# A change to a kernel

A Trainium2 kernel in raw Bass. Each change is traced through the code before it is run; then its result is given, and at the end why.

## The inputs

From the reference program:

~~~python
kernel_name = 'mk_hybrid_d1_jaxref_r8_7be352'
~~~

The reference program's inputs, by name, type and shape:

~~~text
L0_attn_a_x: float32 [2, 512, 256]
L0_attn_a_qkv: float32 [256, 768]
L0_attn_a_o_proj: float32 [256, 256]
L0_attn_a_gamma: float32 [256]
L0_attn_a_beta: float32 [256]
L0_attn_b_D_param: float32 [256]
L0_attn_b_log_dt: float32 [256]
L0_attn_b_A_real_log: float32 [256, 8]
L0_attn_b_A_imag: float32 [256, 8]
L0_attn_b_C_re: float32 [256, 8]
L0_attn_b_C_im: float32 [256, 8]
L0_ffn_gate_w: float32 [256, 768]
L0_ffn_up_w: float32 [256, 768]
L0_ffn_down_w: float32 [768, 256]
L0_ffn_gate_scale: float32 [768]
L0_ffn_up_scale: float32 [768]
L0_ffn_down_scale: float32 [256]
~~~

## The kernel

This version passes the check below. Parts that the changes do not touch are left out, as marked.

~~~python
from contextlib import ExitStack
import numpy as np
import concourse.bass as bass
from concourse import mybir
F32 = mybir.dt.float32
F16 = mybir.dt.float16
BF16 = mybir.dt.bfloat16
U32 = mybir.dt.uint32
I32 = mybir.dt.int32
ALU = mybir.AluOpType
ACT = mybir.ActivationFunctionType
AX_X = mybir.AxisListType.X
P = 128
EPS = 1e-5
MASKED = -3.0e38
WARM_UP = 14
WARM_BETWEEN = 8
ROUND = 1.5 * 2.0**23
FP8_LARGEST = 464.0
LOG2E = float(np.float32(np.log2(np.e)))
LN2_HI = 0.693145751953125
LN2_LO = float(np.log(2.0) - LN2_HI)
TWO_PI = [6.28125, 0.0019340515136718750, float(2 * np.pi - 6.28125 - 0.0019340515136718750)]
PI_BELOW = float(np.nextafter(np.float32(np.pi), np.float32(0)))
def hybrid_layer(nc, x, qkv, o_proj, gamma, beta, d_param, log_dt, a_real_log, a_imag, c_re, c_im,
                 gate_w, up_w, down_w, gate_scale, up_scale, down_scale, out):
    B, S, H = x.shape
    KEY = qkv.shape[1] // 3
    I = gate_w.shape[1]
    N = a_imag.shape[1]
    T = S // P
    C = H // P
    M = I // P
    K = B * T
    HN = C * N
    assert KEY == H and C == 2 and T == 4 and B == 2 and H * 2 == 512
    ctx = ExitStack()
    with ctx:
        def sb(name, shape, dt=F32):
            return ctx.enter_context(nc.sbuf_tensor(name, shape, dt))
        def sem(name):
            return ctx.enter_context(nc.semaphore(name))
# ... lines 43 to 73 left out
        largest = sb("largest", [P, 4])
        beyond = sb("beyond", [P, 4])
        down_scale_all = sb("down_scale_all", [P, H])
        ident = sb("ident", [P, P])
        ident16 = sb("ident16", [P, P], BF16)
# ... lines 79 to 83 left out
        param_rows = sb("param_rows", [4 * C, P])
        params = sb("params", [P, 4 * C])
        gammas, betas, log_dts, d_params = (params[:, C * n:C * n + C] for n in range(4))
        scale_rows = sb("scale_rows", [2 * M, P])
        scales = sb("scales", [P, 2 * M])
        gate_scales, up_scales = scales[:, 0:M], scales[:, M:2 * M]
        stats = sb("stats", [P, 4, K, 6])
        mean_var = sb("mean_var", [P, 4, K, 2])
        var_eps = sb("var_eps", [P, 5, K])
        rstd = sb("rstd", [P, 5, K])
        one_rstd = sb("one_rstd", [P, K])
        std = sb("std", [P, K])
        mean_rstd = sb("mean_rstd", [P, 4, K])
        neg_mean_rstd = sb("neg_mean_rstd", [P, 4, K])
        neg_x_plus = sb("neg_x_plus", [P, K])
        bound = sb("bound", [P, 8, M])
        up_scales_fit = sb("up_scales_fit", [P, M])
        h_head = sb("h_head", [P, C, S], F16)
        h_tail = sb("h_tail", [P, C, S], F16)
        silu_table = sb("silu_table", [P, 1])
        gated = sb("gated", [P, 2, S])
        FUSED = 4
        fused = sb("fused", [P, FUSED, S])
        f_head = sb("f_head", [P, M, S], F16)
        f_tail = sb("f_tail", [P, M, S], F16)
        s4d_in = sb("s4d_in", [P, 4, HN])
        e_in = sb("e_in", [P, HN + C])
        s4d = sb("s4d", [P, 40, HN + C])
        two_k = sb("two_k", [P, HN + C], I32)
        taps = sb("taps", [P, 2, C])
        taps_all = sb("taps_all", [P, 2, H])
        x_lag = sb("x_lag", [P, T, H])
        psum = ctx.enter_context(nc.psum_tensor("psum", [P, 8, 512], F32))
        x_loaded = [sem(f"x_loaded{n}") for n in range(K // 2)]
        q_loaded, k_loaded, v_loaded, wo_loaded = sem("q_loaded"), sem("k_loaded"), sem("v_loaded"), sem("wo_loaded")
        params_loaded, scales_loaded = sem("params_loaded"), sem("scales_loaded")
        a_loaded, c_loaded = sem("a_loaded"), sem("c_loaded")
        angle_ready, omega_loaded = sem("angle_ready"), sem("omega_loaded")
        w_loaded = [sem("gate_loaded"), sem("up_loaded"), sem("down_loaded")]
        down_scale_loaded = sem("down_scale_loaded")
        taps_spread, taps_loaded, out_stored = sem("taps_spread"), sem("taps_loaded"), sem("out_stored")
        pool_step = sem("pool_step")
        ident_ready, consts_ready = sem("ident_ready"), sem("consts_ready")
        params_turned, params_ready = sem("params_turned"), sem("params_ready")
        scales_turned, scales_ready = sem("scales_turned"), sem("scales_ready")
        dve_step = sem("dve_step")
        stats_ready = [sem(f"stats_ready{n}") for n in range(4)]
        rstd_ready = [sem(f"rstd_ready{n}") for n in range(4)]
        shift_ready = [sem(f"shift_ready{n}") for n in range(4)]
        std_ready, z2_ready, mean_back = sem("std_ready"), sem("z2_ready"), sem("mean_back")
        z_ready, z_by_act, z_turned = sem("z_ready"), sem("z_by_act"), sem("z_turned")
        xn_by_act, xn_by_dve = sem("xn_by_act"), sem("xn_by_dve")
        w_turned_pe, w_turned_ready = sem("w_turned_pe"), sem("w_turned_ready")
        wqk_made, wvo_made, wqk_ready, wvo_ready = sem("wqk_made"), sem("wvo_made"), sem("wqk_ready"), sem("wvo_ready")
        g_made, g_by_act, g_by_dve = sem("g_made"), sem("g_by_act"), sem("g_by_dve")
        v_made, v_by_act, v_by_dve = sem("v_made"), sem("v_by_act"), sem("v_by_dve")
        x_plus_ready = sem("x_plus_ready")
        scores_made, max_ready, probs_ready = sem("scores_made"), sem("max_ready"), sem("probs_ready")
        probs_turned, probs_cols_ready = sem("probs_turned"), sem("probs_cols_ready")
        attn_made, x1_ready = sem("attn_made"), sem("x1_ready")
        squares_ready, norms_made, norms_read = sem("squares_ready"), sem("norms_made"), sem("norms_read")
        x_plus_scales_ready = sem("x_plus_scales_ready")
        beyond_ready, beyond_summed, beyond_read = sem("beyond_ready"), sem("beyond_summed"), sem("beyond_read")
        fit_ready, bound_squared, bound_ready = sem("fit_ready"), sem("bound_squared"), sem("bound_ready")
        grid_ready, gate_up_ready, down_ready = sem("grid_ready"), sem("gate_up_ready"), sem("down_ready")
        down_rounded = sem("down_rounded")
        h_ready = [sem("h_first_ready"), sem("h_second_ready")]
        h_turned, h_head_ready, h_tail_ready = sem("h_turned"), sem("h_head_ready"), sem("h_tail_ready")
        gate_made, up_made, gated_ready = sem("gate_made"), sem("up_made"), sem("gated_ready")
        fused_ready, f_head_ready = sem("fused_ready"), sem("f_head_ready")
        f_tail_by_pool, f_tail_by_dve = sem("f_tail_by_pool"), sem("f_tail_by_dve")
        down_made, down_read = sem("down_made"), sem("down_read")
        x2_ready, x3_ready, lag_ready, x4_by_pool, x4_by_dve = sem("x2_ready"), sem("x3_ready"), sem("lag_ready"), sem("x4_by_pool"), sem("x4_by_dve")
        tanh_in, tanh_out, trig_in, trig_out, magnitude_ready, taps_ready = sem("tanh_in"), sem("tanh_out"), sem("trig_in"), sem("trig_out"), sem("magnitude_ready"), sem("taps_ready")
        POOL_TAILS = [(1, 3, 4), (1, 2, 4), (1, 2, 4), (1, 3, 4)]
        DVE_TAILS = [tuple(m for m in range(M) if m not in tiles) for tiles in POOL_TAILS]
        BANK_WT, BANK_WQK, BANK_WVO, BANK_PARAMS, BANK_SCALES, BANK_NORMS = [4, 5, 3], 2, 3, 7, 4, 5
        BANK_Z = [[0, 1], [4, 5]]
        BANK_G = [[6, 7], [0, 1]]
        BANK_V = [[2, 3], [4, 5]]
        BANK_S, BANK_PT, BANK_O = [6, 7], [2, 3], [0, 1]
        raws = (gate_raw, up_raw, down_raw)
        I_ALL = slice(0, C * I)
        def flat(tensor):
            return tensor[:].rearrange("p c n -> p (c n)")
        lifted = (flat(x2)[:, I_ALL], flat(scaled_down)[:, I_ALL], flat(down_raw))
        BANK_H, BANK_GATE, BANK_UP, BANK_DOWN = [4, 5], [6, 2], [7, 3], [0, 1]
        x_tiles = x.rearrange("b (t p) h -> p (b t) h", p=P)
        out_tiles = out.rearrange("b (t p) h -> p (b t) h", p=P)
        tile_of = [(b, t) for b in range(B) for t in range(T)]
        BANK_LAST = BANK_DOWN + BANK_H
        def down_columns(n, t):
            if n == 2 * B - 1:
                return psum[:, BANK_LAST[t], 0:H]
            return psum[:, BANK_DOWN[t // 2], H * (t % 2):H * (t % 2) + H]
        HALVES = (slice(0, S // 2), slice(S // 2, S))
        def parts_of(n, m):
            return enumerate(HALVES) if n == 2 * B - 1 and m == M - 1 else [(0, slice(0, S))]
        block = ctx.enter_context(nc.Block())
        @block.sync
        def _(sp):
            def load_x(n):
                sp.dma_start(x_in[:, 2 * n:2 * n + 2, :], x_tiles[:, 2 * n:2 * n + 2, :]).then_inc(x_loaded[n], 16)
            def load_chunks(to, array, loaded):
                sp.dma_start(to, array.rearrange("(c p) n -> p c n", p=P)).then_inc(loaded, 16)
            def load_rows(to, vectors, loaded):
                at = 0
                for vector in vectors:
                    n = vector.shape[0] // P
                    sp.dma_start(to[at:at + n, :], vector.rearrange("(m p) -> m p", p=P)).then_inc(loaded, 16)
                    at += n
# ... lines 195 to 206 left out
            load_chunks(down_raw[:], down_w, w_loaded[2])
            sp.dma_start(down_scale_all[:], down_scale.partition_broadcast(P)).then_inc(down_scale_loaded, 16)
            def store(tiles):
                sp.dma_start(out_tiles[:, tiles, :], x4[:, tiles, :]).then_inc(out_stored, 16)
# ... lines 211 to 220 left out
        def _(pool):
            count = [0]
            def step(ins):
                count[0] += 1
                ins.then_inc(pool_step, 1)
                pool.wait_ge(pool_step, count[0])
            step(pool.memset(ident[:], 0.0))
            pool.affine_select(out=ident[:], in_=ident[:], compare_op=ALU.not_equal, fill=1.0, base=0,
                               pattern=[[-1, P]], channel_multiplier=1).then_inc(ident_ready, 1)
            step(pool.memset(neg_half[:], -0.5))
            def load_s4d(n, array, loaded):
                pool.dma_start(s4d_in[:, n, :].rearrange("p (c n) -> p c n", c=C),
                               array.rearrange("(c p) n -> p c n", p=P)).then_inc(loaded, 16)
            def inverse_std(n, k, count=1, twice=False, negative_mean=False, with_std=False):
                pool.wait_ge(stats_ready[n], k + count)
                factor, eps = (1.0 + EPS, EPS * EPS) if twice else (1.0, EPS)
                mark(pool.tensor_scalar(var_eps[:, n, k:k + count], mean_var[:, n, k:k + count, 1], factor, eps, ALU.mult, ALU.add))
                if negative_mean:
                    mark(pool.tensor_scalar(mean_rstd[:, n, k:k + count], mean_var[:, n, k:k + count, 0], -1.0, 1.0,
                                            ALU.mult, ALU.mult))
                settle()
# ... lines 242 to 251 left out
            def mark(ins):
                count[0] += 1
                ins.then_inc(pool_step, 1)
            def settle():
                pool.wait_ge(pool_step, count[0])
            at = lambda n: s4d[:, n, 0:HN]
            omega, cr, ci, decay = s4d_in[:, 1, :], s4d_in[:, 2, :], s4d_in[:, 3, :], at(7)
            def product(n, left, right, op=ALU.mult):
                mark(pool.tensor_tensor(at(n), left, right, op))
# ... lines 261 to 302 left out
            def taps_end():
                parts = [s4d[:, n, 0:HN].rearrange("p (c n) -> p c n", c=C) for n in (33, 37)]
                width = N
                while width > 1:
                    width //= 2
                    for part in parts:
                        mark(pool.tensor_tensor(part[:, :, 0:width], part[:, :, 0:width], part[:, :, width:2 * width], ALU.add))
                    settle()
                mark(pool.tensor_scalar(s4d[:, 38, 0:C], parts[0][:, :, 0], 2.0, 1.0, ALU.mult, ALU.mult))
                settle()
                pool.tensor_tensor(taps[:, 0, :], s4d[:, 38, 0:C], d_params, ALU.add)
                pool.tensor_scalar(taps[:, 1, :], parts[1][:, :, 0], 2.0, 1.0, ALU.mult, ALU.mult).then_inc(taps_ready, 1)
            def constants():
                load_s4d(2, c_re, c_loaded)
                load_s4d(3, c_im, c_loaded)
                pool.memset(pos_half[:], 0.5)
                pool.memset(ones16[:], 1.0)
                pool.memset(ones[:], 1.0)
                step(pool.memset(mask[:], 0.0))
                pool.affine_select(out=mask[:], in_=mask[:], compare_op=ALU.is_ge, fill=MASKED, base=0,
                                   pattern=[[-1, P]], channel_multiplier=1)
                pool.tensor_copy(ident16[:], ident[:]).then_inc(consts_ready, 1)
            def x_plus_scales():
                step(pool.tensor_scalar(var_eps[:, 4, :], mean_var[:, 0, :, 1], EPS, 1.0, ALU.add, ALU.mult))
                step(pool.tensor_tensor(rstd[:, 4, :], var_eps[:, 4, :], neg_half[:], ALU.pow))
                pool.tensor_scalar(one_rstd[:], rstd[:, 4, :], 1.0, 1.0, ALU.add, ALU.mult)
                step(pool.tensor_tensor(mean_rstd[:, 0, :], mean_var[:, 0, :, 0], rstd[:, 4, :], ALU.mult))
                pool.tensor_scalar(neg_x_plus[:], mean_rstd[:, 0, :], -1.0, 1.0, ALU.mult,
                                   ALU.mult).then_inc(x_plus_scales_ready, 1)
            pieces = [slice(S * n, S * n + S) for n in range(C * I // S)]
            def round_weight(w, rounded, ready):
                pool.wait_ge(grid_ready, w + 1)
                for part in pieces:
                    mark(pool.tensor_tensor(lifted[w][:, part], flat(raws[w])[:, part], grid[w][:, part], ALU.add))
                settle()
                for part in pieces:
                    last = pool.tensor_tensor(flat(rounded)[:, part], lifted[w][:, part], grid[w][:, part], ALU.subtract)
                last.then_inc(ready, 1)
            def angle_squares():
                pool.wait_ge(trig_in, 1)
                mark(pool.tensor_tensor(at(27), decay, decay, ALU.mult))
                mark(pool.tensor_tensor(at(28), omega, omega, ALU.mult))
                pool.wait_ge(trig_out, 1)
                pool.tensor_scalar(at(15), at(10), -1.0, 1.0, ALU.mult, ALU.add)
                mark(pool.tensor_scalar(at(14), at(10), 2.0, 1.0, ALU.mult, ALU.mult))
                settle()
                pool.tensor_tensor(at(28), at(27), at(28), ALU.add).then_inc(angle_ready, 1)
# ... lines 350 to 371 left out
            def tail(n, m):
                pool.wait_ge(f_head_ready, M * n + m + 1)
                pool.tensor_tensor(f_tail[:, m, :], fused[:, m % FUSED, :], f_head[:, m, :],
                                   ALU.subtract).then_inc(f_tail_by_pool, 1)
            def residual(n, new, old, tiles, ready):
                for k in tiles:
                    pool.wait_ge(down_read, K * n + k + 1)
                    pool.tensor_tensor(new[:, k, :], scaled_down[:, k, :], old[:, k, :], ALU.add).then_inc(ready, 1)
            def lag_tap(t):
                pool.wait_ge(taps_loaded, 1)
                pool.wait_ge(z2_ready, t + 1)
                pool.tensor_tensor(x_lag[:, t, :], normed[:, t, :], taps_all[:, 1, :], ALU.mult).then_inc(lag_ready, 1)
# ... lines 384 to 407 left out
        def _(act):
            def turned(w):
                act.wait_ge(w_turned_pe, w + 1)
                act.activation(w_turned[:, w, :, :].rearrange("p c n -> p (c n)"), psum[:, BANK_WT[w], :],
                               ACT.Copy).then_inc(w_turned_ready, 1)
            def xn_chunk(b):
                act.wait_ge(params_ready, 1)
                act.wait_ge(z_turned, C * b + 1)
                act.activation(xn_cols[:, b, 0, :], psum[:, BANK_Z[b][0], :], ACT.Identity, scale=gammas[:, 0:1],
                               bias=betas[:, 0:1]).then_inc(xn_by_act, 1)
            def g_part(b):
                act.wait_ge(g_made, C * b + 1)
                act.activation(g_cols[:, b, 0, :], psum[:, BANK_G[b][0], :], ACT.Copy,
                               scale=float(KEY) ** -0.5).then_inc(g_by_act, 1)
            def v_part(b):
                act.wait_ge(v_made, 2 * b + 1)
                act.activation(v_rows[:, b, 0:2, :].rearrange("p t n -> p (t n)"), psum[:, BANK_V[b][0], :],
                               ACT.Copy).then_inc(v_by_act, 1)
# ... lines 426 to 454 left out
            def square_weights(w):
                act.wait_ge(w_loaded[w], 16)
                act.activation(square[w][:], flat(raws[w]), ACT.Square).then_inc(squares_ready, 1)
            def add_norm(k):
                act.wait_ge(x_plus_scales_ready, 1)
                act.activation(x_plus[:, k, :], x_in[:, k, :], ACT.Identity, scale=one_rstd[:, k:k + 1],
                               bias=neg_x_plus[:, k:k + 1]).then_inc(x_plus_ready, 1)
            def normalise(n, k, source):
                t = k % T
                act.wait_ge(shift_ready[n], k + 1)
                act.activation(h_rows[:, k % T, :], source[:, k, :], ACT.Identity, scale=rstd[:, n, k:k + 1],
                               bias=neg_mean_rstd[:, n, k:k + 1]).then_inc(h_ready[t // 2], 1)
            def exp_scores(k):
                W = P * (k % T + 1)
                act.wait_ge(max_ready, k + 1)
                if k >= 2:
                    act.wait_ge(probs_turned, k - 1)
                act.activation(probs[:, k % 2, 0:W], psum[:, BANK_S[k % 2], 0:W], ACT.Exp,
                               bias=neg_max[:, k:k + 1], accum_out=row_sum[:, k:k + 1]).then_inc(probs_ready, 1)
            def copy_probs(k):
                W = P * (k % T + 1)
                act.wait_ge(probs_turned, k + 1)
                if k >= 2:
                    act.wait_ge(attn_made, k - 1)
                act.activation(probs_cols[:, k % 2, 0:W], psum[:, BANK_PT[k % 2], 0:W],
                               ACT.Copy).then_inc(probs_cols_ready, 1)
            def copy_h(n, half):
                act.wait_ge(h_turned, 2 * n + half + 1)
                act.activation(h_head[:, :, HALVES[half]], psum[:, BANK_H[half], :].rearrange("p (c s) -> p c s", c=C),
                               ACT.Copy).then_inc(h_head_ready, 1)
# ... lines 485 to 491 left out
            for k in range(T):
                add_norm(k)
            for k in range(2, K):
                exp_scores(k)
                copy_probs(k - 1)
                if k < 2 + T:
                    add_norm(k + 2)
                if k >= 6:
                    normalise(1, 2 * (k - 6), x1)
                    normalise(1, 2 * (k - 6) + 1, x1)
            copy_probs(K - 1)
            copy_h(0, 0)
            copy_h(0, 1)
            act.activation(silu_table[:], params[:, 0:1], ACT.Silu)
            def gate(n, m):
                act.wait_ge(gate_made, M * n + m + 1)
                act.activation(gated[:, m % 2, :], psum[:, BANK_GATE[m % 2], :], ACT.Silu,
                               scale=gate_scales[:, m:m + 1]).then_inc(gated_ready, 1)
            def head(n, m):
                for part, cols in parts_of(n, m):
                    act.wait_ge(fused_ready, M * n + m + part + 1)
                    act.activation(f_head[:, m, cols], fused[:, m % FUSED, cols], ACT.Copy).then_inc(f_head_ready, 1)
            def copy_taps():
                act.wait_ge(taps_spread, 1)
                act.activation(taps_all[:].rearrange("p k h -> p (k h)"), psum[:, BANK_H[0], :],
                               ACT.Copy).then_inc(taps_loaded, 1)
            def z_rows(k):
                act.wait_ge(shift_ready[2], k + 1)
                act.activation(normed[:, k, :], x2[:, k, :], ACT.Identity, scale=rstd[:, 2, k:k + 1],
                               bias=neg_mean_rstd[:, 2, k:k + 1]).then_inc(z2_ready, 1)
            def put_mean_back(k):
                act.activation(x3[:, k, :], x3[:, k, :], ACT.Identity, scale=1.0,
                               bias=mean_var[:, 2, k, 0:1]).then_inc(mean_back, 1)
            for n in range(2 * B):
                tiles = range(T * (n - 1), T * n)
                if n >= 1:
                    copy_h(n, 1)
                gate(n, 0)
                gate(n, 1)
                head(n, 0)
                gate(n, 2)
                head(n, 1)
                if n == 0:
                    for k in (T, T + 1):
                        normalise(1, k, x1)
                if n in (1, 2):
                    z_rows(tiles[0])
                    z_rows(tiles[1])
                if n == 3:
                    for k in range(T):
                        put_mean_back(k)
                gate(n, 3)
                if n in (1, 2):
                    z_rows(tiles[2])
                    z_rows(tiles[3])
                head(n, 2)
                if n == 0:
                    for k in (T + 2, T + 3):
                        normalise(1, k, x1)
                gate(n, 4)
                if n == 3:
                    put_mean_back(T)
                    put_mean_back(T + 2)
                head(n, 3)
                if n in (1, 2):
                    normalise(3, tiles[0], x3)
                    normalise(3, tiles[1], x3)
                if n == 0:
                    copy_taps()
                gate(n, 5)
                head(n, 4)
                if n < 3:
                    copy_h(n + 1, 0)
                if n in (1, 2):
                    normalise(3, tiles[2], x3)
                    normalise(3, tiles[3], x3)
                head(n, 5)
            act.wait_ge(x4_by_dve, 2)
            act.dma_start(out_tiles[:, K - 1, :], x4[:, K - 1, :]).then_inc(out_stored, 16)
        @block.vector
        def _(dve):
            count = [0]
            def step(ins):
                count[0] += 1
                ins.then_inc(dve_step, 1)
                dve.wait_ge(dve_step, count[0])
            def mark(ins):
                count[0] += 1
                ins.then_inc(dve_step, 1)
            def settle():
                dve.wait_ge(dve_step, count[0])
            def tile_stats(n, tiles, source):
                for k in tiles:
                    mark(dve.bn_stats(stats[:, n, k, :], source[:, k, :]))
                settle()
                for k in tiles:
                    dve.bn_aggr(mean_var[:, n, k, :], stats[:, n, k, :]).then_inc(stats_ready[n], 1)
            def normalise(tiles):
                for k in tiles:
                    dve.wait_ge(rstd_ready[0], k + 1)
                    dve.tensor_scalar(normed[:, k, :], x_in[:, k, :], mean_var[:, 0, k, 0:1], rstd[:, 0, k:k + 1],
                                      ALU.subtract, ALU.mult).then_inc(z_ready, 1)
            def first_stats(k):
                dve.wait_ge(x_loaded[k // 2], 16)
                tile_stats(0, [k, k + 1], x_in)
            def xn_chunk(b):
                dve.wait_ge(params_ready, 1)
                dve.wait_ge(z_turned, C * b + 2)
                dve.tensor_scalar(xn_cols[:, b, 1, :], psum[:, BANK_Z[b][1], :], gammas[:, 1:2], betas[:, 1:2],
                                  ALU.mult, ALU.add).then_inc(xn_by_dve, 1)
            def g_chunk(b):
                dve.wait_ge(g_made, C * b + 2)
                dve.tensor_scalar(g_cols[:, b, 1, :], psum[:, BANK_G[b][1], :], float(KEY) ** -0.5, None,
                                  ALU.mult).then_inc(g_by_dve, 1)
            def v_half(b):
                dve.wait_ge(v_made, 2 * b + 2)
                dve.tensor_copy(v_rows[:, b, 2:4, :].rearrange("p t n -> p (t n)"),
                                psum[:, BANK_V[b][1], :]).then_inc(v_by_dve, 1)
            W2 = HN + C
            st = lambda n, w=HN: s4d[:, n, 0:w]
            def exp_reduce():
                dve.wait_ge(a_loaded, 32)
                step(dve.tensor_scalar(st(0, W2), e_in[:], LOG2E, ROUND, ALU.mult, ALU.add))
                step(dve.tensor_scalar(st(0, W2), st(0, W2), -ROUND, None, ALU.add))
                step(dve.scalar_tensor_tensor(out=st(1, W2), in0=st(0, W2), scalar=-LN2_HI, in1=e_in[:], op0=ALU.mult, op1=ALU.add))
                step(dve.scalar_tensor_tensor(out=st(2, W2), in0=st(0, W2), scalar=-LN2_LO, in1=st(1, W2), op0=ALU.mult, op1=ALU.add))
                step(dve.tensor_scalar(st(4, W2), st(0, W2), -127.0, 128.0, ALU.max, ALU.min))
                dve.tensor_scalar(two_k[:], st(4, W2), 127.0, 2.0**23, ALU.add, ALU.mult).then_inc(tanh_in, 1)
            def exp_finish():
                dve.wait_ge(tanh_in, 1)
                dve.wait_ge(tanh_out, 1)
                step(dve.tensor_scalar(st(4, W2), st(3, W2), -1.0, 1.0, ALU.mult, ALU.add))
                step(dve.reciprocal(st(5, W2), st(4, W2)))
                step(dve.scalar_tensor_tensor(out=st(6, W2), in0=st(3, W2), scalar=1.0, in1=st(5, W2), op0=ALU.add, op1=ALU.mult))
                step(dve.tensor_tensor(st(7, W2), st(6, W2), two_k[:].bitcast(F32), ALU.mult))
            def exp_times_dt():
                dve.wait_ge(omega_loaded, 16)
                for c in range(C):
                    dt = s4d[:, 7, HN + c:HN + c + 1]
                    cs = slice(N * c, N * c + N)
                    dve.tensor_scalar(s4d[:, 8, cs], s4d[:, 7, cs], dt, -1.0, ALU.mult, ALU.mult)
                    mark(dve.tensor_scalar(s4d[:, 13, cs], s4d_in[:, 1, cs], dt, None, ALU.mult))
                settle()
            def reduce_angle():
                step(dve.tensor_scalar(st(14), st(13), 1.0 / (2.0 * np.pi), ROUND, ALU.mult, ALU.add))
                step(dve.tensor_scalar(st(14), st(14), -ROUND, None, ALU.add))
                for part in TWO_PI:
                    step(dve.scalar_tensor_tensor(out=st(13), in0=st(14), scalar=-part, in1=st(13), op0=ALU.mult, op1=ALU.add))
                dve.tensor_scalar(st(9), st(13), -PI_BELOW, PI_BELOW, ALU.max, ALU.min).then_inc(trig_in, 1)
            def magnitude():
                dve.wait_ge(angle_ready, 1)
                dve.reciprocal(st(16), st(15))
                dve.reciprocal(st(29), st(28)).then_inc(magnitude_ready, 1)
            def grid_begin(w):
                dve.wait_ge(w_loaded[w], 16)
                mark(dve.tensor_scalar(grid[w][:].bitcast(U32), flat(raws[w]).bitcast(U32), 0x7F800000, None, ALU.bitwise_and))
            def grid_end(w):
                settle()
                dve.tensor_scalar(grid[w][:], grid[w][:], 2.0**-6, 1.5 * 2.0**20, ALU.max, ALU.mult).then_inc(grid_ready, 1)
            halves = [slice(M * H // 2 * n, M * H // 2 * (n + 1)) for n in range(2)]
            def lift_down(half):
                dve.wait_ge(grid_ready, 3)
                part = halves[half]
                mark(dve.tensor_tensor(flat(down_raw)[:, part], flat(down_raw)[:, part], grid[2][:, part], ALU.add))
            def lower_down(half):
                settle()
                part = halves[half]
                dve.tensor_tensor(flat(down_q)[:, part], flat(down_raw)[:, part], grid[2][:, part],
                                  ALU.subtract).then_inc(down_rounded, 1)
            def largest_weight(w):
                rounded = (gate16, up16, down_q)[w]
                mark(dve.tensor_reduce(largest[:, w:w + 1], flat(rounded), AX_X, ALU.max, apply_absolute_value=True))
            def mark_beyond():
                settle()
                step(dve.tensor_reduce(largest[:, 3:4], largest[:, 0:3], AX_X, ALU.max))
                dve.tensor_scalar(beyond[:, 0:1], largest[:, 3:4], FP8_LARGEST, None, ALU.is_gt).then_inc(beyond_ready, 1)
            def void_beyond():
                dve.wait_ge(beyond_summed, 1)
                dve.tensor_scalar(beyond[:, 1:2], psum[:, BANK_H[0], 0:1], 0.0, 3e38, ALU.is_gt,
                                  ALU.mult).then_inc(beyond_read, 1)
                dve.wait_ge(beyond_read, 1)
                step(dve.tensor_scalar(beyond[:, 2:3], beyond[:, 1:2], 3e38, None, ALU.mult))
                step(dve.tensor_tensor(beyond[:, 3:4], beyond[:, 2:3], beyond[:, 2:3], ALU.subtract))
                step(dve.tensor_scalar(down_scale_all[:], down_scale_all[:], beyond[:, 3:4], None, ALU.add))
            def read_norms():
                dve.wait_ge(norms_made, 1)
                mark(dve.tensor_scalar(bound[:, 0, :], psum[:, BANK_NORMS, 0:M], 2.26, 5e-4, ALU.mult, ALU.add))
                dve.tensor_scalar(bound[:, 1, :], psum[:, BANK_NORMS, M:2 * M], 2.26, 5e-4, ALU.mult,
                                  ALU.add).then_inc(norms_read, 1)
            def bound_gate_up():
                dve.wait_ge(norms_read, 1)
                dve.wait_ge(scales_ready, 1)
                mark(dve.tensor_tensor(bound[:, 2, :], gate_scales, up_scales, ALU.mult))
                settle()
                mark(dve.tensor_tensor(bound[:, 2, :], bound[:, 2, :], bound[:, 2, :], ALU.mult))
                mark(dve.tensor_tensor(bound[:, 1, :], bound[:, 1, :], bound[:, 0, :], ALU.mult))
                settle()
                dve.scalar_tensor_tensor(out=bound[:, 3, :], in0=bound[:, 1, :], scalar=65536.0, in1=bound[:, 2, :],
                                         op0=ALU.mult, op1=ALU.mult).then_inc(bound_squared, 1)
            def fit_powers():
                dve.wait_ge(bound_ready, 1)
                step(dve.tensor_scalar(bound[:, 5, :].bitcast(U32), bound[:, 4, :].bitcast(U32), 0x7F800000, None, ALU.bitwise_and))
                step(dve.tensor_scalar(bound[:, 6, :], bound[:, 5, :], 2.0**-80, 2.0**-14, ALU.max, ALU.mult))
                step(dve.reciprocal(bound[:, 7, :], bound[:, 6, :]))
                dve.tensor_tensor(up_scales_fit[:], up_scales, bound[:, 7, :], ALU.mult).then_inc(fit_ready, 1)
            def h_tails(n, half):
                dve.wait_ge(h_head_ready, 2 * n + half + 1)
                dve.tensor_tensor(h_tail[:, :, HALVES[half]], psum[:, BANK_H[half], :].rearrange("p (c s) -> p c s", c=C),
                                  h_head[:, :, HALVES[half]], ALU.subtract).then_inc(h_tail_ready, 1)
            def row_max(k):
                dve.wait_ge(scores_made, k + 1)
                dve.tensor_reduce(neg_max[:, k:k + 1], psum[:, BANK_S[k % 2], 0:P * (k % T + 1)], AX_X, ALU.max,
                                  negate=True).then_inc(max_ready, 1)
            def attention_out(k):
                dve.wait_ge(probs_ready, k + 1)
                step(dve.reciprocal(inv_sum[:, k:k + 1], row_sum[:, k:k + 1]))
                dve.wait_ge(attn_made, k + 1)
                dve.wait_ge(x_plus_ready, k + 1)
                dve.scalar_tensor_tensor(out=x1[:, k, :], in0=psum[:, BANK_O[k % 2], 0:H], scalar=inv_sum[:, k:k + 1],
                                         in1=x_plus[:, k, :], op0=ALU.mult, op1=ALU.add).then_inc(x1_ready, 1)
                dve.wait_ge(x1_ready, k + 1)
                tile_stats(1, [k], x1)
            first_stats(0)
            normalise((0, 1))
            first_stats(2)
            exp_reduce()
            normalise((2, 3))
            dve.wait_ge(params_turned, 1)
            dve.tensor_copy(params[:], psum[:, BANK_PARAMS, 0:4 * C]).then_inc(params_ready, 1)
            exp_finish()
            xn_chunk(0)
            first_stats(T)
            first_stats(T + 2)
# ... lines 725 to 756 left out
            attention_out(K - 1)
            dve.wait_ge(down_scale_loaded, 16)
            dve.wait_ge(gate_up_ready, 2)
            dve.wait_ge(down_rounded, 2)
            def ffn_scale(j):
                k, t = j % K, j % T
                dve.wait_ge(down_made, j // 2 + 1 if j < 3 * T else 3 * T // 2 + j % T + 1)
                dve.tensor_tensor(scaled_down[:, k, :], down_columns(j // T, t), down_scale_all[:], ALU.mult).then_inc(down_read, 1)
            def x2_stats(tiles):
                dve.wait_ge(x2_ready, tiles[-1] + 1)
                tile_stats(2, tiles, x2)
            def x3_stats(tiles):
                dve.wait_ge(x3_ready, tiles[-1] + 1)
                tile_stats(3, tiles, x3)
            def convolve(tiles):
                dve.wait_ge(taps_loaded, 1)
                for k in tiles:
                    dve.wait_ge(std_ready, k + 1)
                    dve.wait_ge(z2_ready, k + 1)
                    ins = dve.scalar_tensor_tensor(out=x3[:, k, :], in0=taps_all[:, 0, :], scalar=std[:, k:k + 1],
                                                   in1=normed[:, k, :], op0=ALU.add, op1=ALU.mult)
                    if k < T:
                        ins.then_inc(x3_ready, 1)
                    else:
                        mark(ins)
                if tiles[0] < T:
                    return
                settle()
                for k in tiles:
                    dve.wait_ge(lag_ready, k - T + 1)
                    dve.tensor_tensor(x3[:, k, :], x3[:, k, :], x_lag[:, k - T, :], ALU.add).then_inc(x3_ready, 1)
            def fuse(n, m):
                i = M * n + m
                dve.wait_ge(gated_ready, i + 1)
                dve.wait_ge(up_made, i + 1)
                if m - FUSED in POOL_TAILS[n]:
                    dve.wait_ge(f_tail_by_pool, M // 2 * n + POOL_TAILS[n].index(m - FUSED) + 1)
                for _, cols in parts_of(n, m):
                    dve.scalar_tensor_tensor(out=fused[:, m % FUSED, cols], in0=psum[:, BANK_UP[m % 2], cols],
                                             scalar=up_scales_fit[:, m:m + 1], in1=gated[:, m % 2, cols],
                                             op0=ALU.mult, op1=ALU.mult).then_inc(fused_ready, 1)
            def tail(n, m):
                for part, cols in parts_of(n, m):
                    dve.wait_ge(f_head_ready, M * n + m + part + 1)
                    dve.tensor_tensor(f_tail[:, m, cols], fused[:, m % FUSED, cols], f_head[:, m, cols],
                                      ALU.subtract).then_inc(f_tail_by_dve, 1)
            for n in range(2 * B):
                if n >= 1:
                    h_tails(n, 1)
                if n == 3:
                    fuse(n, 0)
                    void_beyond()
                if n >= 1:
                    for j in range(T * (n - 1), T * n):
                        ffn_scale(j)
                if n in (1, 2):
                    tiles = list(range(T * (n - 1), T * n))
                    first, second = tiles[:2], tiles[2:]
                    fuse(n, 0)
                    x2_stats(first)
                    x2_stats(second)
                    fuse(n, 1)
                    fuse(n, 2)
                    tail(n, 0)
                    convolve(first)
                    x3_stats(first)
                    fuse(n, 3)
                    convolve(second)
                    x3_stats(second)
                    fuse(n, 4)
                    tail(n, 3)
                    fuse(n, 5)
                    h_tails(n + 1, 0)
                    tail(n, 5)
                    continue
                for m in range(M):
                    if n == 0 or m > 0:
                        fuse(n, m)
                    if n == 3 and m == 1:
                        tail(n, 0)
                    if n == 0 and m == M - 1:
                        h_tails(1, 0)
                    if m in DVE_TAILS[n] and (n == 0 or m > 0):
                        tail(n, m)
                    if n == 0 and m in POOL_TAILS[0]:
                        largest_weight(POOL_TAILS[0].index(m))
                if n == 0:
                    mark_beyond()
            def add_x3(t):
                k = T + t
                dve.wait_ge(down_read, K + k + 1)
                dve.scalar_tensor_tensor(out=x4[:, k, :], in0=scaled_down[:, k, :], scalar=mean_var[:, 2, k, 0:1],
                                         in1=x3[:, k, :], op0=ALU.add, op1=ALU.add).then_inc(x4_by_dve, 1)
            for t in (0, 1):
                ffn_scale(3 * T + t)
            add_x3(1)
            for t in (2, 3):
                ffn_scale(3 * T + t)
            add_x3(3)
        @block.tensor
        def _(pe):
            def column(bank, start, width):
                return psum[:, bank, start:start + width]
            pe.wait_ge(ident_ready, 1)
            def warm_up(times):
                for n in range(times):
                    pe.transpose(column(BANK_NORMS, 0, P), ident[:], ident[:])
            warm_up(WARM_UP)
            def turn_w(w, loaded):
                pe.wait_ge(loaded, 16)
                for kc in range(C):
                    for c in range(C):
                        last = pe.transpose(column(BANK_WT[w], kc * H + c * P, P),
                                            qkv_sb[:, c, w * KEY + kc * P:w * KEY + kc * P + P], ident[:])
                last.then_inc(w_turned_pe, 1)
            def fold(bank, left, right):
                for c in range(C):
                    for kc in range(C):
                        last = pe.matmul(column(bank, c * H, H), w_turned[:, left, kc, c * P:c * P + P], right(kc),
                                         start=(kc == 0), stop=(kc == C - 1))
                return last
            def turn_z(b, tiles=range(T)):
                for t in tiles:
                    pe.wait_ge(z_by_act if b else z_ready, t + 1)
                    for c in range(C):
                        turned = pe.transpose(column(BANK_Z[b][c], t * P, P), normed[:, T * b + t, c * P:c * P + P], ident[:])
                        if t == T - 1:
                            turned.then_inc(z_turned, 1)
            def make_g(b):
                pe.wait_ge(xn_by_act, b + 1)
                pe.wait_ge(xn_by_dve, b + 1)
                for j in range(C):
                    for c in range(C):
                        last = pe.matmul(column(BANK_G[b][j], 0, S), wqk[:, c, j * P:j * P + P], xn_cols[:, b, c, :],
                                         start=(c == 0), stop=(c == C - 1))
                    last.then_inc(g_made, 1)
            def make_v(b):
                for t in range(T):
                    for c in range(C):
                        last = pe.matmul(column(BANK_V[b][t // 2], H * (t % 2), H), xn_cols[:, b, c, t * P:t * P + P],
                                         wvo[:, c, :], start=(c == 0), stop=(c == C - 1))
                    if t % 2:
                        last.then_inc(v_made, 1)
# ... lines 900 to 915 left out
            def scores(k):
# ... lines 917 to 926 left out
                W = P * (i + 1)
# ... lines 928 to 932 left out
            def turn_probs(k):
                pe.wait_ge(probs_ready, k + 1)
                if k == 0:
                    pe.wait_ge(v_by_act, 1)
                    pe.wait_ge(v_by_dve, 1)
                if k >= 2:
                    pe.wait_ge(probs_cols_ready, k - 1)
                for t in range(k % T + 1):
                    last = pe.transpose(column(BANK_PT[k % 2], t * P, P), probs[:, k % 2, t * P:t * P + P], ident[:])
                last.then_inc(probs_turned, 1)
            def attend(k):
                b, i = tile_of[k]
                pe.wait_ge(probs_cols_ready, k + 1)
                if k == T:
                    pe.wait_ge(v_by_act, 2)
                    pe.wait_ge(v_by_dve, 2)
                if k >= 2:
                    pe.wait_ge(x1_ready, k - 1)
                for t in range(i + 1):
                    last = pe.matmul(column(BANK_O[k % 2], 0, H), probs_cols[:, k % 2, t * P:t * P + P],
                                     v_rows[:, b, t, :], start=(t == 0), stop=(t == i))
                last.then_inc(attn_made, 1)
            def channel_norms():
                pe.wait_ge(squares_ready, 2)
                pe.wait_ge(v_by_dve, 2)
                for w in range(2):
                    for m in range(M):
                        for c in range(C):
                            last = pe.matmul(column(BANK_NORMS, M * w + m, 1), square[w][:, c * I + m * P:c * I + m * P + P],
                                             ones16[:, 0:1], start=(c == 0), stop=(c == C - 1))
                last.then_inc(norms_made, 1)
            def turn_h(n, half, first=False):
                pe.wait_ge(h_ready[half], n * 2 + 2)
                if not first:
                    pe.wait_ge(h_tail_ready, 2 * (n - 1) + half + 1)
                for c in range(C):
                    for t in (2 * half, 2 * half + 1):
                        last = pe.transpose(column(BANK_H[half], c * S // 2 + t % 2 * P, P), h_rows[:, t, c * P:c * P + P], ident[:])
                last.then_inc(h_turned, 1)
# ... lines 972 to 981 left out
            pe.wait_ge(scales_ready, 1)
            make_v(1)
            for k in range(2, K):
                scores(k)
                attend(k - 2)
                turn_probs(k - 1)
                if k == 4:
                    channel_norms()
            pe.wait_ge(norms_read, 1)
            turn_h(0, 0, first=True)
            turn_probs(K - 1)
            attend(K - 2)
            turn_h(0, 1, first=True)
            attend(K - 1)
            pe.wait_ge(gate_up_ready, 2)
            def gate_up(n, m):
                for w, banks, made, read in ((gate16, BANK_GATE, gate_made, gated_ready), (up16, BANK_UP, up_made, fused_ready)):
                    if m >= 2:
                        pe.wait_ge(read, n * M + (m - 1))
                    for part, ready in ((h_head, h_head_ready), (h_tail, h_tail_ready)):
                        for c in range(C):
                            if m == 0 and w is gate16 and c == 0:
                                pe.wait_ge(ready, 2 * n + 2)
                            last = pe.matmul(column(banks[m % 2], 0, S), w[:, c, m * P:m * P + P], part[:, c, :],
                                             start=(part is h_head and c == 0), stop=(part is h_tail and c == C - 1))
                    last.then_inc(made, 1)
            def gate_up_half(n, m, half):
                cols = HALVES[half]
                if half == 0:
                    pe.wait_ge(gated_ready, (n - 1) * M + (m + 5))
                    pe.wait_ge(fused_ready, (n - 1) * M + (m + 5))
                for part, ready in ((h_head, h_head_ready), (h_tail, h_tail_ready)):
                    pe.wait_ge(ready, 2 * n + (half + 1))
                    for w, banks, made in ((gate16, BANK_GATE, gate_made), (up16, BANK_UP, up_made)):
                        for c in range(C):
                            last = pe.matmul(column(banks[m % 2], cols.start, S // 2), w[:, c, m * P:m * P + P],
                                             part[:, c, cols], start=(part is h_head and c == 0),
                                             stop=(part is h_tail and c == C - 1), skip_group_check=True)
                        if half == 1 and part is h_tail:
                            last.then_inc(made, 1)
            def down(n, m, tiles=range(T)):
                later = 1 if n == 2 * B - 1 and m == M - 1 and tiles[0] >= T // 2 else 0
                if m in POOL_TAILS[n]:
                    pe.wait_ge(f_tail_by_pool, n * (M // 2) + (POOL_TAILS[n].index(m) + 1))
                else:
                    pe.wait_ge(f_tail_by_dve, n * (M // 2) + (DVE_TAILS[n].index(m) + 1 + later))
                pe.wait_ge(down_ready, m + 1)
                if n == 0 and m == 0:
                    pe.wait_ge(x1_ready, K)
                for t in tiles:
                    for part in (f_head, f_tail):
                        last = pe.matmul(down_columns(n, t), part[:, m, t * P:t * P + P], down16[:, m, :],
                                         start=(m == 0 and (t % 2 == 0 or n == 2 * B - 1) and part is f_head),
                                         stop=(m == M - 1 and part is f_tail), skip_group_check=True)
                    if m == M - 1 and (t % 2 or n == 2 * B - 1):
                        last.then_inc(down_made, 1)
            def spread_taps():
                pe.wait_ge(taps_ready, 1)
                for k in range(2):
                    for c in range(C):
                        last = pe.matmul(column(BANK_H[0], k * H + c * P, P), taps[:, k, c:c + 1].to_broadcast([P, P]),
                                         ident[:], start=True, stop=True)
                last.then_inc(taps_spread, 1)
            LAG = 3
            HALVED = [(), (0,), (0,), (0, 1)]
            def ffn_pass(n):
                for m in range(M):
                    if m in HALVED[n]:
                        gate_up_half(n, m, 1)
                    else:
                        gate_up(n, m)
                    if n == 0 and m == 4:
                        spread_taps()
                    if n == 3 and m == 0:
                        pe.wait_ge(beyond_ready, 1)
                        pe.matmul(column(BANK_H[0], 0, 1), ones[:], beyond[:, 0:1], start=True,
                                  stop=True).then_inc(beyond_summed, 1)
                    if m >= LAG:
                        down(n, m - LAG)
            for n in range(2 * B):
                ffn_pass(n)
                if n == 2 * B - 1:
                    break
                if n == 0:
                    pe.wait_ge(taps_loaded, 1)
                turn_h(n + 1, 0)
                down(n, M - 3)
                for m in HALVED[n + 1]:
                    gate_up_half(n + 1, m, 0)
                turn_h(n + 1, 1)
                down(n, M - 2)
                down(n, M - 1)
            down(2 * B - 1, M - 3)
            for t in range(T):
                for m in (M - 2, M - 1):
                    down(2 * B - 1, m, (t,))
_INS = ['x', 'qkv', 'o_proj', 'gamma', 'beta', 'd_param', 'log_dt', 'a_real_log', 'a_imag', 'c_re', 'c_im',
        'gate_w', 'up_w', 'down_w', 'gate_scale', 'up_scale', 'down_scale']
def kernel(L0_attn_a_x, L0_attn_a_qkv, L0_attn_a_o_proj, L0_attn_a_gamma, L0_attn_a_beta, L0_attn_b_D_param,
           L0_attn_b_log_dt, L0_attn_b_A_real_log, L0_attn_b_A_imag, L0_attn_b_C_re, L0_attn_b_C_im, L0_ffn_gate_w,
           L0_ffn_up_w, L0_ffn_down_w, L0_ffn_gate_scale, L0_ffn_up_scale, L0_ffn_down_scale):
    import concourse.bacc as bacc
    from concourse.bass_utils import run_bass_kernel_spmd
    given = (L0_attn_a_x, L0_attn_a_qkv, L0_attn_a_o_proj, L0_attn_a_gamma, L0_attn_a_beta, L0_attn_b_D_param,
             L0_attn_b_log_dt, L0_attn_b_A_real_log, L0_attn_b_A_imag, L0_attn_b_C_re, L0_attn_b_C_im, L0_ffn_gate_w,
             L0_ffn_up_w, L0_ffn_down_w, L0_ffn_gate_scale, L0_ffn_up_scale, L0_ffn_down_scale)
    nc = bacc.Bacc("TRN2", target_bir_lowering=False, num_devices=1)
    arrays, aps = {}, []
    for name, value in zip(_INS, given):
        array = np.ascontiguousarray(value)
        arrays[f"in_{name}"] = array
        aps.append(nc.dram_tensor(f"in_{name}", array.shape, mybir.dt.from_np(array.dtype), kind="ExternalInput").ap())
    out = nc.dram_tensor("out", arrays["in_x"].shape, F32, kind="ExternalOutput").ap()
    hybrid_layer(nc, *aps, out)
# ... lines 1096 to 1098 left out
~~~

## The check

Each version is built for the chip and then run in the instruction-level simulator with its race detector on. The run must end, and the outputs must be finite and agree with the reference within bounds. A version can fail by a data race, a semaphore race, a deadlock, NaN or inf, wrong values, a read of memory that it has not written, or a refusal by the build. The simulator fills memory that was never written with NaN and refuses most reads of bytes that still belong to an earlier tile. The race detector takes semaphore waits and drains, with what follows from them, as order. Queue order serves between TensorE's matmuls and transposes, except in the row-tile case below; on another engine it does not order a compute instruction's write after an earlier compute instruction's read, whatever the distance. It also counts as data races, when nothing orders them, two engines on one PSUM bank and 32-partition quadrant, reads included; two matmuls from different row tiles of one tiling mode into one bank and quadrant; and two Pool instructions in which different Q7 cores both read or both write the same 16 partitions, the cores being counted from each operand's start partition. A wait on an engine's compute instruction covers its earlier compute instructions. Most reads of SBUF or PSUM bytes last written under another tensor's name are refused, padding included.

## Change 1, to the kernel above

~~~diff
--- before.py
+++ after.py
@@ -130,6 +130,7 @@
         stats_ready = [sem(f"stats_ready{n}") for n in range(4)]
         rstd_ready = [sem(f"rstd_ready{n}") for n in range(4)]
         shift_ready = [sem(f"shift_ready{n}") for n in range(4)]
+        means_voided = sem("means_voided")
         std_ready, z2_ready, mean_back = sem("std_ready"), sem("z2_ready"), sem("mean_back")
         z_ready, z_by_act, z_turned = sem("z_ready"), sem("z_by_act"), sem("z_turned")
         xn_by_act, xn_by_dve = sem("xn_by_act"), sem("xn_by_dve")
@@ -538,6 +539,7 @@
                     z_rows(tiles[0])
                     z_rows(tiles[1])
                 if n == 3:
+                    act.wait_ge(means_voided, 1)
                     for k in range(T):
                         put_mean_back(k)
                 gate(n, 3)
@@ -672,7 +674,7 @@
                 dve.wait_ge(beyond_read, 1)
                 step(dve.tensor_scalar(beyond[:, 2:3], beyond[:, 1:2], 3e38, None, ALU.mult))
                 step(dve.tensor_tensor(beyond[:, 3:4], beyond[:, 2:3], beyond[:, 2:3], ALU.subtract))
-                step(dve.tensor_scalar(down_scale_all[:], down_scale_all[:], beyond[:, 3:4], None, ALU.add))
+                dve.tensor_scalar(mean_var[:, 2, :, 0], mean_var[:, 2, :, 0], beyond[:, 3:4], None, ALU.add).then_inc(means_voided, 1)
             def read_norms():
                 dve.wait_ge(norms_made, 1)
                 mark(dve.tensor_scalar(bound[:, 0, :], psum[:, BANK_NORMS, 0:M], 2.26, 5e-4, ALU.mult, ALU.add))
@@ -803,12 +805,11 @@
             for n in range(2 * B):
                 if n >= 1:
                     h_tails(n, 1)
-                if n == 3:
-                    fuse(n, 0)
-                    void_beyond()
                 if n >= 1:
                     for j in range(T * (n - 1), T * n):
                         ffn_scale(j)
+                if n == 3:
+                    fuse(n, 0)
                 if n in (1, 2):
                     tiles = list(range(T * (n - 1), T * n))
                     first, second = tiles[:2], tiles[2:]
@@ -834,6 +835,7 @@
                         fuse(n, m)
                     if n == 3 and m == 1:
                         tail(n, 0)
+                        void_beyond()
                     if n == 0 and m == M - 1:
                         h_tails(1, 0)
                     if m in DVE_TAILS[n] and (n == 0 or m > 0):
@@ -844,6 +846,7 @@
                     mark_beyond()
             def add_x3(t):
                 k = T + t
+                dve.wait_ge(means_voided, 1)
                 dve.wait_ge(down_read, K + k + 1)
                 dve.scalar_tensor_tensor(out=x4[:, k, :], in0=scaled_down[:, k, :], scalar=mean_var[:, 2, k, 0:1],
                                          in1=x3[:, k, :], op0=ALU.add, op1=ALU.add).then_inc(x4_by_dve, 1)
@@ -1028,6 +1031,8 @@
                 pe.wait_ge(down_ready, m + 1)
                 if n == 0 and m == 0:
                     pe.wait_ge(x1_ready, K)
+                if n == 2 * B - 1 and m == 0:
+                    pe.wait_ge(beyond_read, 1)
                 for t in tiles:
                     for part in (f_head, f_tail):
                         last = pe.matmul(down_columns(n, t), part[:, m, t * P:t * P + P], down16[:, m, :],
@@ -1043,7 +1048,7 @@
                                          ident[:], start=True, stop=True)
                 last.then_inc(taps_spread, 1)
             LAG = 3
-            HALVED = [(), (0,), (0,), (0, 1)]
+            HALVED = [(), (), (), (0, 1)]
             def ffn_pass(n):
                 for m in range(M):
                     if m in HALVED[n]:
~~~

### Trace

1. Diff hunks, in order.
 - New semaphore `means_voided`.
 - ACT at n==3: a wait on it before `put_mean_back(0..3)`.
 - `void_beyond`: its last op now adds `beyond[:, 3:4]` to `mean_var[:, 2, :, 0]` instead of `down_scale_all`, and increments `means_voided`.
 - DVE at n==3: `fuse(3,0)` now follows `ffn_scale(8..11)`, and `void_beyond()` follows `tail(3,0)` at m==1.
 - `add_x3`: a wait on `means_voided`.
 - PE `down(3,0)`: a wait on `beyond_read`.
 - `HALVED` empties for n=1 and 2, so `gate_up(n,0)` replaces the two halves on banks 6 and 7.

2. Operand of the new op. `mean_var[:, 2, :, 0]` is [128, 8] fp32 with step 2, in SBUF, read and written at identical addresses; `beyond[:, 3:4]` is a [P,1] pointer scalar. Both are legal on VectorE. Are all eight means written? `x2_stats` runs over tiles 0..3 at n=1 and 4..7 at n=2, so yes. The `bn_aggr` writes come before the `settle()` in the later `tile_stats(3, ...)`, and that wait covers earlier DVE work.

3. Could Pool still be reading those means? `inverse_std` is partly left out. Its printed lines read `mean_var[:, n, k, 0]` into `mean_rstd`, and ACT `z_rows(k)` waits `shift_ready[2]` k+1 for the shift made of the mean. DVE `convolve` waits `z2_ready` up to 8 in pass 2, and `std_ready` up to 8. The new write follows both waits. ACT reads the means only in `put_mean_back`: the n==3 wait precedes k=0..3 and, by program order, the T and T+2 calls. `add_x3` has its own wait.

4. Values. With no weight beyond the limit, the matmul gives 0, so `is_gt` gives 0, 0·3e38 = 0, and 0−0 = 0. The means keep their values and `down_scale_all` is untouched. Each `beyond` column is waited for (`beyond_read`, then `step`) before its reader.

5. Does the ACT wait close a cycle? Before it stand gate(3,0), gate(3,1), head(3,0), gate(3,2), head(3,1). DVE needs `fuse(3,1)`, then `tail(3,0)` (`f_head_ready` 19, from head(3,0)), then `beyond_summed`. PE issues that matmul at m=0, after `gate_up_half(3,0,1)` and `beyond_ready` from pass 0. gate(3,2) needs PE `gate_up(3,2)`, which waits `gated_ready` and `fused_ready` 19, from the m=0 tiles. Nothing in this chain needs `fuse(3,2)`, a Pool tail or `mean_back`, so a hidden Pool wait on `mean_back` cannot loop back.

6. Does `down(3,0)` hang on `beyond_read`? It is issued at m=3 after `gate_up(3,3)`, whose wait is 20 on both counts, met by `fuse(3,1)`. `void_beyond` follows directly on DVE and needs no later PE work. No cycle.

7. Bank 4 at n==3. The `beyond` matmul writes column 0 after `gate_up_half(3,0,1)` has waited `h_tail_ready` 8, so copies and tails of bank 4 are finished. `down_columns(3,2)` is bank 4 too, with a start flag. Moving `void_beyond` behind `tail(3,0)` means the tail count alone no longer covers the PSUM read; the added `beyond_read` wait comes before every `down(3,0)` matmul and orders it.

8. Banks 0 and 1. `ffn_scale(8..11)` reads them and needs `down_made` 5 and 6, from `down(2,5)`, issued before `ffn_pass(3)`. `down(3,0)` overwrites them after `tail(3,0)`, which DVE still issues after those scales. Reuse of `scaled_down[0..3]` follows DVE's `x2_ready` waits.

9. The removed halves for n=1 and 2 took waits with them: `gated_ready`/`fused_ready` at 6(n−1)+5 and per-half h waits. `gate_up(n,0)` has no bank wait as m<2. Can it overwrite banks 6 and 7 while m=4 of the previous pass is read? PE first runs `down(n-1,5)`, waiting `f_tail_by_dve` 3n. That is `tail(n-1,5)`, behind `fuse(n-1,4)` and `fuse(n-1,5)`, and each fuse waited its gated tile. Both readers are done.

10. Its h operands: `gate_up(n,0)` waits `h_head_ready` 2n+2 and then `h_tail_ready` 2n+2, both halves. DVE issues `h_tails(n,1)` first in pass n; ACT issues `copy_h(n,1)` first; PE has already issued `turn_h(n,1)`. At n=1 the values are 4 and 4, at n=2 6 and 6. `turn_h(n+1,1)` keeps its own `h_tail_ready` wait. `gate_made` and `up_made` still gain one per tile, and `fuse(n,0)`, through `up_made`, still follows `down(n-1,4)` and its tail's read of `fused[0]`.

11. Weighing: no fault was met. The riskiest access is the PE start-write of bank 4 in `down(3,0)` against `void_beyond`'s PSUM read, closed by `pe.wait_ge(beyond_read, 1)`. Second is the mean write against Pool's reads, closed by `z2_ready`. The forecast is a pass; the left-out Pool program is the residual doubt.

Verdict before the run: it passes the check (chance of passing: 88 in 100).

### Result

The version passed the check.

## Why change 1 passed

A near version failed with a data race:

~~~text
PsumBankConflict: PSUM bank conflict (core 0): PE WRITE(psum) and the earlier DVE READ(psum) both use PSUM bank 4, partitions 0-31, and nothing orders them: the earlier instruction is DVE instruction #209 and engine PE is only synchronized with DVE instructions through #208.
[cut]
~~~

From that version to this one:

~~~diff
--- before.py
+++ after.py
@@ -1032,4 +1032,6 @@
                 if n == 0 and m == 0:
                     pe.wait_ge(x1_ready, K)
+                if n == 2 * B - 1 and m == 0:
+                    pe.wait_ge(beyond_read, 1)
                 for t in tiles:
                     for part in (f_head, f_tail):
~~~

The weakest place is PSUM bank 4 in the last pass. `void_beyond` reads column 0 of `BANK_H[0]`, which is bank 4, and `down_columns(3, 2)` resolves to `BANK_LAST[2]`, also bank 4.

In the earlier kernel `void_beyond()` stood before `tail(3, 0)` on VectorE. The `f_tail_by_dve` wait of `down(3, 0)`, at value 10, therefore covered the read. The change issues `void_beyond()` right after `tail(n, 0)` at m == 1, so that count now ends one instruction before the read. The added `pe.wait_ge(beyond_read, 1)` restores the order, because the semaphore is incremented by the reading instruction itself.

The near version lacks only those two lines. Its message reports a PE write and a DVE read on bank 4, with PE synchronized only through DVE #208 while the read is #209. Likely #208 is `tail(3, 0)` and #209 is the `beyond[:, 1:2]` read.

The deciding rule is the check's: two engines on one bank and quadrant must be ordered. The Trainium skill's PSUM page states the same hazard for the chip, where such a collision raises an error. The chip itself was not run.

The trace in hindsight. The forecast was right. Step 7 decided it: it saw that "the tail count alone no longer covers the PSUM read" and named `beyond_read` as the order, which the near version's message confirms.

One clause of step 5 is too broad: the chain does need Pool tails, those of pass 2, because PE reaches pass 3 only after the `f_tail_by_pool` waits of `down(2, m)`; it needs no Pool tail of pass 3, and the step's conclusion stands. Recounted: 19, 20, 8, `down_made` 5 and 6, 3n for the tail wait and 2n+2 for the h waits all agree with the printed lines.

Step 3 rested partly on the left-out part of `inverse_std`. The result settles, for the simulator, that Pool's reads of the means precede the new write, and that the left-out Pool program makes no cycle with the wait on `means_voided`.

To carry over. When a PSUM read is moved later on its engine, check whether the count that the next writer of that bank waits for still includes the read, or whether the read has its own semaphore that the writer waits on.
